# Two stacked residual LoRA linear layers with per-sample adapters and bias

A Trainium2 kernel in raw Bass, and a series of changes to it. Each change is traced through the code, then its result is given.

The kernel adds the identity to both weight matrices, splits its matmul operands into a float32r high part (scalar engine) and a remainder (vector engine), and forms each product from three partial products of those parts. Pass P1 and pass P2 build the merged matrix into MA and MB, and the GT, BP, TR and TB steps build the low-rank factors RG and G. Then sixteen row tiles run over three PSUM banks each from SETS, with a transposed U tile and the factor buffer R adding the adapter terms and the bias. The sync engine issues all loads and stores, and gpsimd fills the constants and clears R. Each engine follows a fixed program list, and one counting semaphore for each engine but sync, read through the positions in pe_at, act_at, dve_at and pool_at, and the DMA semaphores order them.

## The inputs

The reference program's inputs, by name, type and shape:

~~~text
x: float32 [8, 256, 1024]
itok_B_0_2: int32 [8]
itok_B_0_23: int32 [8]
L0_cond_W: float32 [1024, 1024]
L0_cond_lora_A: float32 [5, 1024, 32]
L0_cond_lora_B_w: float32 [1024, 32]
L1_cond_W: float32 [1024, 1024]
L1_cond_b: float32 [1024]
L1_cond_lora_As: float32 [32, 1024, 16]
L1_cond_lora_Bs: float32 [32, 16, 1024]
~~~

## The kernel

This version passes the check below.

~~~python
from contextlib import ExitStack
import concourse.bass as bass
from concourse import mybir
ACT = mybir.ActivationFunctionType
ALU = mybir.AluOpType
BF16 = mybir.dt.bfloat16
F32 = mybir.dt.float32
F32R = mybir.dt.float32r
I32 = mybir.dt.int32
B, T, D, RA, RB, NL, NS = 8, 256, 1024, 32, 16, 5, 32
S0, S1 = 0.5, 2.0
K = D // 128
NT = B * 2
U = RA + RB
CH = 280
MBW = 512 + 2 * U
RW = 2 * D + U
NWARM = 8
class Order:
    def __init__(self, names):
        self.names = list(names)
        self.at = {n: i + 1 for i, n in enumerate(self.names)}
        assert len(self.at) == len(self.names)
def split_pieces(m):
    return [(0, 256), (256, 512), (512, 1024)] if m == 0 else [(0, 1024)]
def early_loads():
    out = []
    for m in range(K):
        out.append(("C0", m, 0))
        for p in range(len(split_pieces(m))):
            out.append(("A", m, p))
        if m == 2:
            out.append(("B0", 0, 0))
        if m == 4:
            out.append(("A1", 0, 0))
        if m >= 4:
            out.append(("C1", 2 * (m - 4), 0))
            out.append(("C1", 2 * (m - 4) + 1, 0))
    out.append(("B1", 0, 0))
    return out
def lora_kernel(nc, xT, w0, w1T, la, lb, las, lbs, bias, i0, i1, out):
    LOADS = early_loads()
    pe_names = (
        [("P1", i) for i in range(K)] + [("GT", c) for c in range(3)] + [("BP", c) for c in range(2)]
        + [("TR", j) for j in range(2)] + [("TB", g, c) for g in range(2) for c in range(2)]
        + [("P2s", m) for m in range(K - 1)] + [("P2", i) for i in range(K)]
    )
    for t in range(NT):
        pe_names += [("U", t), ("UT", t), ("Z1", t), ("Z2", t)]
    pe_at = Order(pe_names).at
    act_prog, dve_prog = [], []
    for kind, m, p in LOADS:
        if kind == "A":
            lo, hi = split_pieces(m)[p]
            if lo <= 128 * m < hi:
                dve_prog.append(("I", kind, m))
        if (kind == "C0" and m < 4) or (kind == "C1" and m >= 4):
            dve_prog.append(("I", kind, m))
        act_prog.append(("H", kind, m, p))
        if kind == "B0":
            act_prog.append(("ZB",))
        dve_prog.append(("L", kind, m, p))
        if kind == "B0":
            dve_prog.append(("LB",))
    for i in range(K):
        act_prog.append(("MH", 0, i))
        dve_prog.append(("ML", 0, i))
    dve_prog += [("TM",)]
    act_prog += [("TMH",), ("GTS", 0), ("GTS", 1)]
    dve_prog += [("TML",), ("GTS", 2)]
    for c in range(2):
        act_prog.append(("BT", c))
        dve_prog.append(("BR", c))
    act_prog += [("BQ", 1), ("BQ", 2), ("BQ", 3)]
    for j in range(2):
        act_prog.append(("GH", j))
        dve_prog.append(("GL", j))
    for g in range(2):
        for c in range(2):
            dve_prog.append(("RG", g, c))
    for g in range(2):
        act_prog.append(("RH", g))
        dve_prog.append(("RL", g))
    act_prog.append(("bH",))
    dve_prog.append(("bL",))
    for h in range(2):
        act_prog.append(("xH", 0, h))
        dve_prog.append(("xL", 0, h))
    def slots(b):
        act_prog.extend([("aH", b), ("gH", b)])
        dve_prog.extend([("aL", b), ("gL", b)])
    slots(0)
    slots(1)
    for i in range(K):
        act_prog.append(("MH", 1, i))
        dve_prog.append(("ML", 1, i))
    for t in range(NT):
        b, h = divmod(t, 2)
        act_prog += [("UH", t), ("ST", t)]
        dve_prog += [("UL", t)]
        if b + 1 < B:
            act_prog.append(("xH", b + 1, h))
            dve_prog.append(("xL", b + 1, h))
            if h == 0 and b >= 1:
                slots(b + 1)
        dve_prog += [("zU", t), ("zO", t)]
        act_prog += [("zF", t)]
        if t == NT - 1:
            dve_prog.append(("zG", t))
    act_at, dve_at = Order(act_prog).at, Order(dve_prog).at
    P2BANK = [3, 4, 1, 2, 5, 6, 7, 0]
    SETS = [(3, 4, 1), (2, 5, 6)]
    TBANK = [7, 0]
    ctx = ExitStack()
    with ctx:
        sem = lambda n: ctx.enter_context(nc.semaphore(n))
        base = -(-nc.sbuf_base // 64) * 64
        arena = ctx.enter_context(nc.sbuf_tensor("arena", [128, (nc.sbuf_usable_end - base) // 4 - 16], F32))
        used = [0]
        def at(name, shape, dt, offset):
            return nc.alloc_sbuf_tensor_at(name, [128] + shape, dt, offset=base + offset)
        def region(size):
            o = used[0]
            used[0] += size
            return o
        ABLK, CBLK = 2144 * 4, 4096
        oA = region(K * ABLK)
        oC1 = region(K * CBLK)
        oCM = region(2 * K * MBW * 4)
        oMA = region(2 * K * 512 * 4)
        oRG = region(16384)
        oB1 = region(8192)
        oGHL = region(8192)
        oS = region(3072)
        oID = region(512)
        oMK = region(64)
        oUS = region(1024)
        assert base + used[0] <= nc.sbuf_usable_end
        A = at("A", [K, 2144], F32R, oA)
        C1 = at("C1", [K, 2, 512], F32R, oC1)
        C0 = at("C0", [K, 2, 512], F32R, oCM)
        MB = at("MB", [2, K, MBW], F32R, oCM)
        gts = at("gts", [D], F32, oCM + 32768)
        ZB = at("ZB", [K, 64], F32R, oCM + 32768 + 4096)
        Rg = at("Rg", [2, D], F32, oCM)
        Brep = at("Brep", [D], F32, oCM + 8192)
        Bt = at("Bt", [D], F32, oCM + 12288)
        braw = at("braw", [D], F32, oCM + 16384)
        bHL = at("bHL", [2, D], F32R, oCM + 20480)
        MA = at("MA", [2, K, 512], F32R, oMA)
        rawA = [at(f"rawA{i}", [D], F32, oMA + 4096 * i) for i in range(4)]
        rawC = [at(f"rawC{i}", [512], F32, oMA + 16384 + 2048 * i) for i in range(4)]
        rawB0 = at("rawB0", [K, RA], F32, oMA + 24576)
        rawA1 = at("rawA1", [B, K, RB], F32, oMA + 25600)
        RG = at("RG", [2, 2, D], F32R, oRG)
        A1 = at("A1", [2, K, B * RB], F32R, oRG)
        rawB1 = at("rawB1", [D], F32, oRG + 8192)
        B1 = at("B1", [2, D], F32R, oB1)
        G = at("G", [2, K, B * RB], F32R, oGHL)
        warm = at("warm", [512], BF16, oGHL)
        Tm = at("Tm", [B, RA], F32, oS)
        THL = at("THL", [2, B, RA], F32R, oS + 1024)
        rawA0 = [at(f"rawA0{i}", [K, RA], F32, oS + 1024 * i) for i in range(2)]
        ST = [at(f"ST{i}", [128], F32R, oS + 2048 + 512 * i) for i in range(2)]
        ident = at("ident", [128], F32, oID)
        mask = at("mask", [B], F32, oMK)
        US = [at(f"US{i}", [128], F32R, oUS + 512 * i) for i in range(2)]
        XHL = [at(f"XHL{i}", [2, K, T], F32R, oA + ABLK * 3 * i) for i in range(2)]
        xraw = [at(f"xraw{i}", [K, T], F32, oA + ABLK * (3 * i + 2)) for i in range(2)]
        zo = [at(f"zo{i}", [D], F32, oA + ABLK * 6 + 4096 * i) for i in range(4)]
        R = [at(f"R{i}", [RW], F32R, oC1 + CBLK * 3 * i) for i in range(2)]
        bank = [ctx.enter_context(nc.psum_tensor(f"bank{i}", [128, 512], F32)) for i in range(8)]
        s_pe, s_act, s_dve = sem("s_pe"), sem("s_act"), sem("s_dve")
        s_pool = sem("s_pool")
        d_A = [sem(f"d_A{i}") for i in range(4)]
        d_A0p = [sem(f"d_A0p{i}") for i in range(3)]
        d_C = [sem(f"d_C{i}") for i in range(4)]
        d_B0, d_A1, d_B1, d_bias = sem("d_lb"), sem("d_las"), sem("d_lbs"), sem("d_bias")
        d_x = [sem(f"d_x{i}") for i in range(2)]
        d_a0 = [sem(f"d_a0{i}") for i in range(2)]
        d_R = [sem(f"d_R{i}") for i in range(2)]
        d_z = [sem(f"d_z{i}") for i in range(4)]
        pool_at = Order(["warm", "id0", "ident", "mk0", "mk1", "mask", "zb", "us0", "us1", "R0", "R1"]).at
        c_index = {}
        for kind, m, _ in LOADS:
            if kind in ("C0", "C1"):
                c_index[kind, m] = len(c_index)
        c_order = sorted(c_index, key=c_index.get)
        def last_a(m):
            return len(split_pieces(m)) - 1
        R_DMAS = {b: (80 if b < 2 else 64) for b in range(B)}
        def r_ready(b):
            return sum(R_DMAS[c] for c in range(b % 2, b + 1, 2))
        block = ctx.enter_context(nc.Block())
        @block.gpsimd
        def _(eng):
            eng.memset(warm[:, :], 0.0).then_inc(s_pool, 1)
            eng.memset(ident[:, :], 0.0).then_inc(s_pool, 1)
            eng.wait_ge(s_pool, pool_at["id0"])
            eng.affine_select(out=ident[:, :], in_=ident[:, :], compare_op=ALU.not_equal, fill=1.0, base=0,
                              pattern=[[-1, 128]], channel_multiplier=1).then_inc(s_pool, 1)
            eng.memset(mask[:, :], S0).then_inc(s_pool, 1)
            eng.wait_ge(s_pool, pool_at["mk0"])
            eng.affine_select(out=mask[:, :], in_=mask[:, :], compare_op=ALU.is_ge, fill=0.0, base=0,
                              pattern=[[-RB, B]], channel_multiplier=1).then_inc(s_pool, 1)
            eng.wait_ge(s_pool, pool_at["mk1"])
            eng.affine_select(out=mask[:, :], in_=mask[:, :], compare_op=ALU.is_ge, fill=0.0, base=RB - 1,
                              pattern=[[RB, B]], channel_multiplier=-1).then_inc(s_pool, 1)
            eng.memset(ZB[:, :, 0:RA].bitcast(F32), 0.0).then_inc(s_pool, 1)
            for i in range(2):
                eng.memset(US[i][:, 0:U].bitcast(F32), 0.0)
                eng.memset(US[i][:, U:U + 1].bitcast(F32), 1.0)
                eng.memset(US[i][:, U + 1:128].bitcast(F32), 0.0).then_inc(s_pool, 1)
            for i in range(2):
                eng.wait_ge(s_pe, pe_at["P2s", 3 * i + 2])
                eng.memset(R[i][:, :].bitcast(F32), 0.0).then_inc(s_pool, 1)
        @block.sync
        def _(eng):
            def load(kind, m, p):
                if kind == "A":
                    lo, hi = split_pieces(m)[p]
                    if m >= 4:
                        eng.wait_ge(s_dve, dve_at["L", "A", m - 4, last_a(m - 4)])
                    s = d_A0p[p] if m == 0 else d_A[m % 4]
                    eng.dma_start(rawA[m % 4][:, lo:hi], w0[128 * m:128 * (m + 1), lo:hi]).then_inc(s, 16)
                elif kind in ("C0", "C1"):
                    n = c_index[kind, m]
                    if n >= 4:
                        k0, m0 = c_order[n - 4]
                        eng.wait_ge(s_dve, dve_at["L", k0, m0, 0])
                    o = 512 * (kind == "C1")
                    eng.dma_start(rawC[n % 4][:, :], w1T[128 * m:128 * (m + 1), o:o + 512]).then_inc(d_C[n % 4], 16)
                elif kind == "B0":
                    eng.dma_start(rawB0[:, :, :], lb).then_inc(d_B0, 16)
                elif kind == "A1":
                    for b in range(B):
                        eng.dma_start(rawA1[:, b, :, :], las[bass.ds(ia1[b], 1), :, :, :].rearrange(
                            "o p k r -> p (o k) r")).then_inc(d_A1, 16)
                elif kind == "B1":
                    for b in range(B):
                        eng.dma_start(rawB1[RB * b:RB * (b + 1), :], lbs[bass.ds(ia1[b], 1), :, :].rearrange(
                            "o r n -> (o r) n")).then_inc(d_B1, 16)
            ia0, ia1 = [], []
            for n, (kind, m, p) in enumerate(LOADS):
                if kind == "A1":
                    for b in range(B):
                        ia1.append(eng.value_load(i1[0:1, b:b + 1], min_val=0, max_val=NS - 1))
                load(kind, m, p)
            for b in range(B):
                ia0.append(eng.value_load(i0[0:1, b:b + 1], min_val=0, max_val=NL - 1))
            def load_a0(b):
                if b >= 2:
                    eng.wait_ge(s_dve, dve_at["aL", b - 2])
                eng.dma_start(rawA0[b % 2][:, :, :], la[bass.ds(ia0[b], 1), :, :, :].rearrange(
                    "o p k r -> p (o k) r")).then_inc(d_a0[b % 2], 16)
            def load_x(b):
                if b >= 2:
                    eng.wait_ge(s_dve, dve_at["xL", b - 2, 1])
                eng.dma_start(xraw[b % 2][:, :, :], xT[b]).then_inc(d_x[b % 2], 16)
            def load_r(b):
                g, q = divmod(b, 4)
                s = d_R[b % 2]
                def move(o, i):
                    eng.dma_start(o.bitcast(F32), i.bitcast(F32)).then_inc(s, 16)
                if b < 2:
                    eng.wait_ge(s_pool, pool_at[f"R{b}"])
                    move(R[b % 2][48:49, 0:2 * D], bHL[0:1, :, :].rearrange("p a n -> p (a n)"))
                else:
                    eng.wait_ge(s_pe, pe_at["Z2", 2 * (b - 2) + 1])
                u = RG[32 * q:32 * q + 32, g, :, :]
                v = B1[RB * b:RB * (b + 1), :, :]
                move(R[b % 2][0:32, 0:2 * D], u.rearrange("p a n -> p (a n)"))
                move(R[b % 2][64:96, 0:D], u[:, 0, :])
                move(R[b % 2][32:48, 0:2 * D], v.rearrange("p a n -> p (a n)"))
                move(R[b % 2][96:112, 0:D], v[:, 0, :])
            def store(t):
                if t < NT - 1:
                    eng.wait_ge(s_act, act_at["zF", t])
                    eng.wait_ge(s_dve, dve_at["zO", t])
                    eng.dma_start(out[128 * t:128 * (t + 1), :], zo[t % 4][:, :]).then_inc(d_z[t % 4], 16)
                else:
                    eng.wait_ge(s_dve, dve_at["zO", t])
                    eng.dma_start(out[128 * t:128 * (t + 1), 512:D], zo[t % 4][:, 512:D]).then_inc(d_z[t % 4], 16)
                    eng.wait_ge(s_act, act_at["zF", t])
                    eng.wait_ge(s_dve, dve_at["zG", t])
                    eng.dma_start(out[128 * t:128 * (t + 1), 0:512], zo[t % 4][:, 0:512]).then_inc(d_z[t % 4], 16)
            eng.wait_ge(s_pe, pe_at["BP", 1])
            eng.dma_start(braw[0:1, :], bias).then_inc(d_bias, 16)
            eng.wait_ge(s_pe, pe_at["TB", 1, 1])
            load_a0(0)
            load_a0(1)
            eng.wait_ge(s_pe, pe_at["P2s", 2])
            load_x(0)
            eng.wait_ge(s_act, act_at["bH",])
            eng.wait_ge(s_dve, dve_at["bL",])
            load_r(0)
            eng.wait_ge(s_pe, pe_at["P2s", 5])
            load_x(1)
            load_r(1)
            for t in range(NT):
                b, h = divmod(t, 2)
                if t >= 1:
                    store(t - 1)
                if h == 0 and b >= 1 and b + 1 < B:
                    load_r(b + 1)
                if h == 0 and b + 2 < B:
                    load_a0(b + 2)
                    load_x(b + 2)
            store(NT - 1)
            for i in range(4):
                eng.wait_ge(d_z[i], 16 * (NT // 4 + (i == (NT - 1) % 4)))
        def parts(kind, m, p):
            if kind == "A":
                lo, hi = split_pieces(m)[p]
                s, v = (d_A0p[p], 16) if m == 0 else (d_A[m % 4], 16 * (m // 4 + (m % 4 != 0)))
                return rawA[m % 4][:, lo:hi], A[:, m, lo:hi], A[:, m, 1088 + lo:1088 + hi], s, v
            if kind in ("C0", "C1"):
                n = c_index[kind, m]
                c = C0 if kind == "C0" else C1
                return rawC[n % 4][:, :], c[:, m, 0, :], c[:, m, 1, :], d_C[n % 4], 16 * (n // 4 + 1)
            if kind == "B0":
                return rawB0[:, :, :], A[:, :, D:D + RA], A[:, :, D + RA:D + 2 * RA], d_B0, 16
            if kind == "A1":
                h, l = (A1[:, x, :, :].rearrange("p k (b r) -> p b k r", b=B) for x in range(2))
                return rawA1[:, :, :, :], h, l, d_A1, 16 * B
            return rawB1[:, :], B1[:, 0, :], B1[:, 1, :], d_B1, 16 * B
        def slot(b, x):
            o = 0 if b % 2 == 0 else U + 512
            return MB[:, x, :, o:o + RA], MB[:, x, :, o + RA:o + U]
        def u_cols(t):
            o = 0 if (t // 2) % 2 == 0 else CH - U
            return slice(o, o + U)
        def z_cols(t):
            if (t // 2) % 2 == 0:
                return slice(U, CH), slice(512, 744), slice(744, D)
            return slice(0, CH - U), slice(792, D), slice(512, 792)
        @block.scalar
        def _(eng):
            def copy(o, i, scale=1.0):
                return eng.activation(o, i, ACT.Copy, scale=scale)
            for op in act_prog:
                k = op[0]
                if k == "H":
                    _, kind, m, p = op
                    raw, h, _, s, v = parts(kind, m, p)
                    eng.wait_ge(s, v)
                    if ("I", kind, m) in dve_at:
                        lo, hi = split_pieces(m)[p] if kind == "A" else (0, 512)
                        if kind != "A" or lo <= 128 * m < hi:
                            eng.wait_ge(s_dve, dve_at["I", kind, m])
                    ins = copy(h, raw, S1 if kind == "B1" else 1.0)
                elif k == "ZB":
                    eng.wait_ge(s_pool, pool_at["zb"])
                    ins = copy(ZB[:, :, RA:2 * RA], rawB0[:, :, :])
                elif k == "MH":
                    _, c, i = op
                    if c == 0:
                        eng.wait_ge(s_pe, pe_at["P1", i])
                        if i == 0:
                            eng.wait_ge(s_dve, dve_at["L", *LOADS[-1]])
                        ins = copy(MA[:, 0, i, :], bank[i][:, :])
                    else:
                        eng.wait_ge(s_pe, pe_at["P2", i])
                        ins = copy(MB[:, 0, i, U:U + 512], bank[P2BANK[i]][:, :])
                elif k == "TMH":
                    eng.wait_ge(s_dve, dve_at["TM",])
                    ins = copy(THL[:, 0, :, :], Tm[:, :, :])
                elif k == "GTS":
                    c = op[1]
                    eng.wait_ge(s_pe, pe_at["GT", c])
                    ins = copy(gts[:, 352 * c:352 * (c + 1)], bank[c][:, 0:352])
                elif k == "BT":
                    c = op[1]
                    eng.wait_ge(s_pe, pe_at["BP", 1])
                    ins = copy(Bt[0:32, 512 * c:512 * (c + 1)], bank[3 + c][32:64, :], S0)
                elif k == "BQ":
                    q = op[1]
                    eng.wait_ge(s_dve, dve_at["BR", 1])
                    ins = copy(Brep[32 * q:32 * q + 32, :], Brep[0:32, :])
                elif k == "GH":
                    j = op[1]
                    eng.wait_ge(s_pe, pe_at["TR", j])
                    ins = copy(G[:, 0, 4 * j:4 * j + 4, :].rearrange("p k n -> p (k n)"), bank[1 + j][:, :])
                elif k == "RH":
                    g = op[1]
                    eng.wait_ge(s_dve, dve_at["RG", g, 1])
                    ins = copy(RG[:, g, 0, :], Rg[:, g, :])
                elif k == "bH":
                    eng.wait_ge(d_bias, 16)
                    ins = copy(bHL[0:1, 0, :], braw[0:1, :])
                elif k == "xH":
                    _, b, h = op
                    if h == 0:
                        eng.wait_ge(d_x[b % 2], 16 * (b // 2 + 1))
                    if b >= 2:
                        eng.wait_ge(s_pe, pe_at["Z2", 2 * (b - 2) + h])
                    elif b == 1:
                        eng.wait_ge(s_pe, pe_at["P2s", 4])
                    ins = copy(XHL[b % 2][:, 0, :, 128 * h:128 * (h + 1)], xraw[b % 2][:, :, 128 * h:128 * (h + 1)])
                elif k == "aH":
                    b = op[1]
                    eng.wait_ge(d_a0[b % 2], 16 * (b // 2 + 1))
                    if b >= 2:
                        eng.wait_ge(s_pe, pe_at["U", 2 * (b - 2) + 1])
                    else:
                        eng.wait_ge(d_R[0], r_ready(0))
                        eng.wait_ge(d_R[1], r_ready(1))
                        eng.wait_ge(s_dve, dve_at["RL", 1])
                    ins = copy(slot(b, 0)[0], rawA0[b % 2][:, :, :])
                elif k == "gH":
                    b = op[1]
                    ins = copy(slot(b, 0)[1], G[:, 0, :, RB * b:RB * (b + 1)].bitcast(F32))
                elif k == "UH":
                    t = op[1]
                    eng.wait_ge(s_pe, pe_at["U", t])
                    if t >= 2:
                        eng.wait_ge(s_pe, pe_at["UT", t - 2])
                    elif t == 0:
                        eng.wait_ge(s_pool, pool_at["us1"])
                    ins = copy(US[t % 2][:, 0:U], bank[SETS[t % 2][0]][:, u_cols(t)])
                elif k == "ST":
                    t = op[1]
                    eng.wait_ge(s_pe, pe_at["UT", t])
                    if t >= 2:
                        eng.wait_ge(s_pe, pe_at["Z2", t - 2])
                    ins = copy(ST[t % 2][:, :], bank[TBANK[t % 2]][:, 0:128])
                elif k == "zF":
                    t = op[1]
                    eng.wait_ge(s_pe, pe_at["Z2", t])
                    if t >= 4:
                        eng.wait_ge(d_z[t % 4], 16 * (t // 4))
                    w = 256 if t == NT - 1 else 512
                    ins = copy(zo[t % 4][:, 0:w], bank[SETS[t % 2][2]][:, 0:w])
                ins.then_inc(s_act, 1)
        @block.vector
        def _(eng):
            def rest(o, i, h):
                return eng.tensor_tensor(o, i, h.bitcast(F32), ALU.subtract)
            eye = ident[:, :]
            for op in dve_prog:
                k = op[0]
                if k == "I":
                    _, kind, m = op
                    p = 0
                    if kind == "A":
                        p = [n for n, (lo, hi) in enumerate(split_pieces(m)) if lo <= 128 * m < hi][0]
                    raw, _, _, s, v = parts(kind, m, p)
                    o = (128 * m - (split_pieces(m)[p][0] if kind == "A" else 0)) % (D if kind == "A" else 512)
                    eng.wait_ge(s, v)
                    eng.wait_ge(s_pool, pool_at["ident"])
                    ins = eng.tensor_tensor(raw[:, o:o + 128], raw[:, o:o + 128], eye, ALU.add)
                elif k == "L":
                    _, kind, m, p = op
                    raw, h, l, s, v = parts(kind, m, p)
                    eng.wait_ge(s_act, act_at["H", kind, m, p])
                    if kind == "B1":
                        ins = eng.scalar_tensor_tensor(out=l, in0=raw, scalar=S1, in1=h.bitcast(F32),
                                                       op0=ALU.mult, op1=ALU.subtract)
                    else:
                        ins = rest(l, raw, h)
                elif k == "LB":
                    ins = rest(A[:, :, 1088 + D:1088 + D + RA], rawB0[:, :, :], A[:, :, D:D + RA])
                elif k == "ML":
                    _, c, i = op
                    eng.wait_ge(s_act, act_at["MH", c, i])
                    if c == 0:
                        ins = rest(MA[:, 1, i, :], bank[i][:, :], MA[:, 0, i, :])
                    else:
                        ins = rest(MB[:, 1, i, U:U + 512], bank[P2BANK[i]][:, :], MB[:, 0, i, U:U + 512])
                elif k == "TM":
                    eng.wait_ge(s_pe, pe_at["GT", 2])
                    eng.wait_ge(s_pool, pool_at["mask"])
                    ins = eng.tensor_tensor(Tm[:, :, :], bank[2][:, 320:352].unsqueeze(1).to_broadcast([128, B, RA]),
                                            mask[:, :].unsqueeze(2).to_broadcast([128, B, RA]), ALU.mult)
                elif k == "TML":
                    eng.wait_ge(s_act, act_at["TMH",])
                    ins = rest(THL[:, 1, :, :], Tm[:, :, :], THL[:, 0, :, :])
                elif k == "GTS":
                    ins = eng.tensor_copy(gts[:, 704:D], bank[2][:, 0:320])
                elif k == "BR":
                    c = op[1]
                    eng.wait_ge(s_act, act_at["BT", c])
                    ins = eng.scalar_tensor_tensor(out=Brep[0:32, 512 * c:512 * (c + 1)], in0=bank[3 + c][0:32, :],
                                                   scalar=S0, in1=Bt[0:32, 512 * c:512 * (c + 1)],
                                                   op0=ALU.mult, op1=ALU.add)
                elif k == "GL":
                    j = op[1]
                    eng.wait_ge(s_act, act_at["GH", j])
                    v = [G[:, x, 4 * j:4 * j + 4, :].rearrange("p k n -> p (k n)") for x in range(2)]
                    ins = rest(v[1], bank[1 + j][:, :], v[0])
                elif k == "RG":
                    _, g, c = op
                    eng.wait_ge(s_pe, pe_at["TB", g, c])
                    eng.wait_ge(s_act, act_at["BQ", 3])
                    ins = eng.tensor_tensor(Rg[:, g, 512 * c:512 * (c + 1)], bank[(5 + 2 * g + c) % 8][:, :],
                                            Brep[:, 512 * c:512 * (c + 1)], ALU.add)
                elif k == "RL":
                    g = op[1]
                    eng.wait_ge(s_act, act_at["RH", g])
                    ins = rest(RG[:, g, 1, :], Rg[:, g, :], RG[:, g, 0, :])
                elif k == "bL":
                    eng.wait_ge(s_act, act_at["bH",])
                    ins = rest(bHL[0:1, 1, :], braw[0:1, :], bHL[0:1, 0, :])
                elif k == "xL":
                    _, b, h = op
                    eng.wait_ge(s_act, act_at["xH", b, h])
                    c = slice(128 * h, 128 * (h + 1))
                    ins = rest(XHL[b % 2][:, 1, :, c], xraw[b % 2][:, :, c], XHL[b % 2][:, 0, :, c])
                elif k == "aL":
                    b = op[1]
                    eng.wait_ge(s_act, act_at["aH", b])
                    ins = rest(slot(b, 1)[0], rawA0[b % 2][:, :, :], slot(b, 0)[0])
                elif k == "gL":
                    b = op[1]
                    ins = eng.tensor_copy(slot(b, 1)[1], G[:, 1, :, RB * b:RB * (b + 1)].bitcast(F32))
                elif k == "UL":
                    t = op[1]
                    eng.wait_ge(s_act, act_at["UH", t])
                    ins = rest(US[t % 2][:, 64:64 + U], bank[SETS[t % 2][0]][:, u_cols(t)], US[t % 2][:, 0:U])
                elif k in ("zU", "zO"):
                    t = op[1]
                    eng.wait_ge(s_pe, pe_at["Z1", t])
                    if t >= 4:
                        eng.wait_ge(d_z[t % 4], 16 * (t // 4))
                    src, du, do = z_cols(t)
                    if k == "zU":
                        ins = eng.tensor_copy(zo[t % 4][:, du], bank[SETS[t % 2][0]][:, src])
                    else:
                        ins = eng.tensor_copy(zo[t % 4][:, do], bank[SETS[t % 2][1]][:, 0:CH])
                elif k == "zG":
                    t = op[1]
                    eng.wait_ge(s_act, act_at["zF", t])
                    ins = eng.tensor_copy(zo[t % 4][:, 256:512], bank[SETS[t % 2][2]][:, 256:512])
                ins.then_inc(s_dve, 1)
        @block.tensor
        def _(eng):
            mm = eng.matmul
            signals = []
            def done(ins, *name):
                signals.append(name)
                ins.then_inc(s_pe, 1)
            eng.wait_ge(s_pool, pool_at["warm"])
            for _ in range(NWARM):
                mm(bank[7][:, :], warm[:, 0:128], warm[:, :], start=True, stop=True)
            AH = lambda m, lo, hi: A[:, m, lo:hi]
            AL = lambda m, lo, hi: A[:, m, 1088 + lo:1088 + hi]
            for m in range(K):
                eng.wait_ge(s_act, act_at["H", "C0", m, 0])
                for i in range(K):
                    c = slice(128 * i, 128 * (i + 1))
                    p = [n for n, (lo, hi) in enumerate(split_pieces(m)) if lo <= 128 * i < hi][0]
                    first = 128 * i == split_pieces(m)[p][0]
                    if first:
                        eng.wait_ge(s_act, act_at["H", "A", m, p])
                    mm(bank[i][:, :], AH(m, c.start, c.stop), C0[:, m, 0, :], start=(m == 0), stop=False)
                    if i == 0:
                        eng.wait_ge(s_dve, dve_at["L", "C0", m, 0])
                    mm(bank[i][:, :], AH(m, c.start, c.stop), C0[:, m, 1, :], start=False, stop=False)
                    if first:
                        eng.wait_ge(s_dve, dve_at["L", "A", m, p])
                    ins = mm(bank[i][:, :], AL(m, c.start, c.stop), C0[:, m, 0, :], start=False, stop=(m == K - 1))
                    if m == K - 1:
                        done(ins, "P1", i)
            eng.wait_ge(s_act, act_at["H", "A1", 0, 0])
            eng.wait_ge(s_dve, dve_at["L", "A1", 0, 0])
            eng.wait_ge(s_dve, dve_at["LB",])
            for c in range(3):
                o = 352 * c
                eng.wait_ge(s_dve, dve_at["ML", 0, c])
                for n, (x, a) in enumerate(((0, AL), (1, AH), (0, AH))):
                    for m in range(K):
                        ins = mm(bank[c][:, 0:352], A1[:, x, m, :], a(m, o, o + 352),
                                 start=(n == 0 and m == 0), stop=(n == 2 and m == K - 1))
                done(ins, "GT", c)
            eng.wait_ge(s_act, act_at["ZB",])
            for c in range(2):
                C = (C0, C1)[c]
                eng.wait_ge(s_dve, dve_at["ML", 0, 3 + c])
                if c == 1:
                    eng.wait_ge(s_dve, dve_at["L", "C1", K - 1, 0])
                for m in range(K):
                    mm(bank[3 + c][0:64, :], A[:, m, D:D + 64], C[:, m, 0, :], start=(m == 0), stop=False)
                    ins = mm(bank[3 + c][0:64, :], ZB[:, m, :], C[:, m, 1, :], start=False, stop=(m == K - 1))
                done(ins, "BP", c)
            eng.wait_ge(s_act, act_at["GTS", 1])
            eng.wait_ge(s_dve, dve_at["GTS", 2])
            for j in range(2):
                for n in range(4):
                    i = 4 * j + n
                    ins = eng.transpose(bank[1 + j][:, 128 * n:128 * (n + 1)], gts[:, 128 * i:128 * (i + 1)], ident[:, :])
                done(ins, "TR", j)
            eng.wait_ge(s_dve, dve_at["TML",])
            eng.wait_ge(s_dve, dve_at["L", "B1", 0, 0])
            eng.wait_ge(s_dve, dve_at["ML", 0, K - 1])
            for g in range(2):
                for c in range(2):
                    bk = bank[(5 + 2 * g + c) % 8]
                    for n, (x, y) in enumerate(((0, 1), (1, 0), (0, 0))):
                        ins = mm(bk[:, :], THL[:, x, 4 * g:4 * g + 4, :].rearrange("p b r -> p (b r)"),
                                 B1[:, y, 512 * c:512 * (c + 1)], start=(n == 0), stop=(n == 2))
                    done(ins, "TB", g, c)
            free = {3: ("BR", 0), 4: ("BR", 1), 1: ("GL", 0), 2: ("GL", 1),
                    5: ("RG", 0, 0), 6: ("RG", 0, 1), 7: ("RG", 1, 0), 0: ("RG", 1, 1)}
            for m in range(K):
                for i in range(K):
                    bk = bank[P2BANK[i]]
                    if m == 0:
                        eng.wait_ge(s_dve, dve_at[free[P2BANK[i]]])
                    c = (128 * i, 128 * (i + 1))
                    mm(bk[:, :], AH(m, *c), C1[:, m, 0, :], start=(m == 0), stop=False)
                    mm(bk[:, :], AH(m, *c), C1[:, m, 1, :], start=False, stop=False)
                    ins = mm(bk[:, :], AL(m, *c), C1[:, m, 0, :], start=False, stop=(m == K - 1))
                    if m == K - 1:
                        done(ins, "P2", i)
                if m < K - 1:
                    done(ins, "P2s", m)
            for t in range(NT):
                b, h = divmod(t, 2)
                even = b % 2 == 0
                bU, bO, bF = (bank[n] for n in SETS[t % 2])
                x = lambda p, k: XHL[b % 2][:, p, k, 128 * h:128 * (h + 1)]
                r = R[b % 2]
                def passes(bk, M, o, w, order, lead=None, before=()):
                    for n, (px, pm) in enumerate(((1, 0), (0, 1), (0, 0))):
                        if n in dict(before):
                            dict(before)[n]()
                        for k in order:
                            if lead is not None:
                                lead(n, k)
                            ins = mm(bk[:, 0:w], x(px, k), M[:, pm, k, o:o + w],
                                     start=(n == 0 and k == order[0]), stop=False, skip_group_check=True)
                    return ins
                def delta(bk, o, w, stop=True):
                    mm(bk[:, 0:w], ST[t % 2][:, :], r[:, D + o:D + o + w], start=False, stop=False,
                       skip_group_check=True)
                    return mm(bk[:, 0:w], ST[t % 2][:, :], r[:, o:o + w], start=False, stop=True,
                              skip_group_check=True)
                def m_ready(n, k):
                    if t == 0 and n == 0:
                        eng.wait_ge(s_act, act_at["MH", 1, k])
                    if t == 0 and n == 1:
                        eng.wait_ge(s_dve, dve_at["ML", 1, k])
                eng.wait_ge(s_dve, dve_at["xL", b, h])
                if h == 0:
                    eng.wait_ge(s_dve, dve_at["gL", b])
                    eng.wait_ge(s_act, act_at["gH", b])
                if t >= 2:
                    eng.wait_ge(s_dve, dve_at["zU", t - 2])
                else:
                    eng.wait_ge(s_dve, dve_at["ML", 1, P2BANK.index(SETS[t][0])])
                ins = passes(bU, MB, 0 if even else MBW - CH, CH, range(K), lead=m_ready)
                done(ins, "U", t)
                if t >= 2:
                    eng.wait_ge(s_dve, dve_at["zO", t - 2])
                else:
                    eng.wait_ge(s_dve, dve_at["ML", 1, P2BANK.index(SETS[t][1])])
                def turn():
                    eng.wait_ge(s_dve, dve_at["UL", t])
                    if t >= 2:
                        eng.wait_ge(s_act, act_at["ST", t - 2])
                    else:
                        eng.wait_ge(s_dve, dve_at["ML", 1, P2BANK.index(TBANK[t])])
                    ins = eng.transpose(bank[TBANK[t % 2]][:, 0:128], US[t % 2][:, :].bitcast(F32), ident[:, :])
                    done(ins, "UT", t)
                passes(bO, MB, CH if even else U, CH, range(K), before=((2, turn),))
                if t >= 2:
                    eng.wait_ge(s_act, act_at["zF", t - 2])
                else:
                    eng.wait_ge(s_dve, dve_at["ML", 1, P2BANK.index(SETS[t][2])])
                def early():
                    eng.wait_ge(s_act, act_at["ST", t])
                    eng.wait_ge(d_R[b % 2], r_ready(b))
                    delta(bU, 464 if even else 792, CH)
                    done(delta(bO, 744 if even else 512, CH), "Z1", t)
                passes(bF, MA, 0, 512, [4, 5, 6, 7, 0, 1, 2, 3], before=((1, early),))
                done(delta(bF, 0, 512), "Z2", t)
            assert signals == [tuple(n) for n in pe_names]
_INS = ["xT", "w0", "w1T", "la", "lb", "las", "lbs", "bias", "i0", "i1"]
def kernel(**inputs):
    import numpy as np
    import concourse.bacc as bacc
    from concourse.bass_utils import run_bass_kernel_spmd
    g = {n: np.asarray(v) for n, v in inputs.items()}
    c = np.ascontiguousarray
    arrays = {
        "xT": c(g["x"].reshape(B, T, K, 128).transpose(0, 3, 2, 1)),
        "w0": c(g["L0_cond_W"]),
        "w1T": c(g["L1_cond_W"].T),
        "la": c(g["L0_cond_lora_A"].reshape(NL, K, 128, RA).transpose(0, 2, 1, 3)),
        "lb": c(g["L0_cond_lora_B_w"].reshape(K, 128, RA).transpose(1, 0, 2)),
        "las": c(g["L1_cond_lora_As"].reshape(NS, K, 128, RB).transpose(0, 2, 1, 3)),
        "lbs": c(g["L1_cond_lora_Bs"]),
        "bias": c(g["L1_cond_b"].reshape(1, D)),
        "i0": c(g["itok_B_0_2"].reshape(1, B)),
        "i1": c(g["itok_B_0_23"].reshape(1, B)),
    }
    nc = bacc.Bacc("TRN2", target_bir_lowering=False, num_devices=1)
    args = [nc.dram_tensor(n, arrays[n].shape, mybir.dt.from_np(arrays[n].dtype), kind="ExternalInput").ap()
            for n in _INS]
    out = nc.dram_tensor("out", (B * T, D), F32, kind="ExternalOutput").ap()
    lora_kernel(nc, *args, out)
    r = run_bass_kernel_spmd(nc, [arrays], core_ids=[0])
    return r.results[0]["out"].reshape(B, T, D)
~~~

## The check

Each version is built for the chip and then run in the instruction-level simulator with its race detector on. The run must end, and the outputs must be finite and agree with the reference within bounds. A version can fail by a data race (a PSUM bank conflict among them), a semaphore race, a deadlock, NaN or inf, wrong values, a read of memory that it has not written, or a refusal by the build. The simulator fills memory that was never written with NaN and refuses most reads of bytes that still belong to an earlier tile.

## Change 1, to the kernel above

~~~diff
--- before.py
+++ after.py
@@ -259,20 +259,18 @@
                 eng.dma_start(xraw[b % 2][:, :, :], xT[b]).then_inc(d_x[b % 2], 16)
             def load_r(b):
                 g, q = divmod(b, 4)
-                s = d_R[b % 2]
-                def move(o, i):
-                    eng.dma_start(o.bitcast(F32), i.bitcast(F32)).then_inc(s, 16)
+                r, s = R[b % 2], d_R[b % 2]
                 if b < 2:
                     eng.wait_ge(s_pool, pool_at[f"R{b}"])
-                    move(R[b % 2][48:49, 0:2 * D], bHL[0:1, :, :].rearrange("p a n -> p (a n)"))
+                    eng.dma_start(r[48:49, 0:2 * D], bHL[0:1, :, :].rearrange("p a n -> p (a n)")).then_inc(s, 16)
                 else:
                     eng.wait_ge(s_pe, pe_at["Z2", 2 * (b - 2) + 1])
                 u = RG[32 * q:32 * q + 32, g, :, :]
                 v = B1[RB * b:RB * (b + 1), :, :]
-                move(R[b % 2][0:32, 0:2 * D], u.rearrange("p a n -> p (a n)"))
-                move(R[b % 2][64:96, 0:D], u[:, 0, :])
-                move(R[b % 2][32:48, 0:2 * D], v.rearrange("p a n -> p (a n)"))
-                move(R[b % 2][96:112, 0:D], v[:, 0, :])
+                eng.dma_start(r[0:32, 0:2 * D], u.rearrange("p a n -> p (a n)")).then_inc(s, 16)
+                eng.dma_start(r[64:96, 0:D], u[:, 0, :]).then_inc(s, 16)
+                eng.dma_start(r[32:48, 0:2 * D], v.rearrange("p a n -> p (a n)")).then_inc(s, 16)
+                eng.dma_start(r[96:112, 0:D], v[:, 0, :]).then_inc(s, 16)
             def store(t):
                 if t < NT - 1:
                     eng.wait_ge(s_act, act_at["zF", t])
@@ -646,14 +644,14 @@
                     eng.wait_ge(s_act, act_at["gH", b])
                 if t >= 2:
                     eng.wait_ge(s_dve, dve_at["zU", t - 2])
-                else:
-                    eng.wait_ge(s_dve, dve_at["ML", 1, P2BANK.index(SETS[t][0])])
+                elif t == 1:
+                    eng.wait_ge(s_dve, dve_at["ML", 1, P2BANK.index(SETS[1][0])])
                 ins = passes(bU, MB, 0 if even else MBW - CH, CH, range(K), lead=m_ready)
                 done(ins, "U", t)
                 if t >= 2:
                     eng.wait_ge(s_dve, dve_at["zO", t - 2])
-                else:
-                    eng.wait_ge(s_dve, dve_at["ML", 1, P2BANK.index(SETS[t][1])])
+                elif t == 1:
+                    eng.wait_ge(s_dve, dve_at["ML", 1, P2BANK.index(SETS[1][1])])
                 def turn():
                     eng.wait_ge(s_dve, dve_at["UL", t])
                     if t >= 2:
@@ -665,8 +663,8 @@
                 passes(bO, MB, CH if even else U, CH, range(K), before=((2, turn),))
                 if t >= 2:
                     eng.wait_ge(s_act, act_at["zF", t - 2])
-                else:
-                    eng.wait_ge(s_dve, dve_at["ML", 1, P2BANK.index(SETS[t][2])])
+                elif t == 1:
+                    eng.wait_ge(s_dve, dve_at["ML", 1, P2BANK.index(SETS[1][2])])
                 def early():
                     eng.wait_ge(s_act, act_at["ST", t])
                     eng.wait_ge(d_R[b % 2], r_ready(b))
~~~

The change has load_r copy F32R views directly, without the bitcasts to F32, and keeps the three ML waits before the bU, bO and bF passes only at t == 1. Two things are to be checked: whether eng.sync may issue a dma_start from an F32R source into the F32R buffer R, and whether at t == 0 the vector engine's ML reads of bank[3], bank[4] and bank[1] precede the matmuls that overwrite them.

`load_r(0)` runs inside `@block.sync`, so the sync engine issues its copies. The first is `eng.dma_start(r[48:49, 0:2 * D], bHL[0:1, :, :].rearrange("p a n -> p (a n)")).then_inc(s, 16)`. `bHL` and `R` are both declared `F32R`, and without a bitcast both operands keep that dtype. The Trainium skill page "DMA: Bandwidth & Descriptors" says that a float32r source is read as float32, so a float32r destination always casts, that a casting DMA must come from GpSimd, and that the build enforces this. Equal dtypes on the two sides do not make it a plain copy.

At t == 0, `m_ready` waits at n == 0 only for `("MH", 1, k)`. The increment of `("MH", 1, 0)` releases both the vector read of bank[3] and the first bU matmul, so that pair is unordered, a second fault. The n == 1 waits reach `("ML", 1, 7)` before bO and bF, so bank[4] and bank[1] are safe. The copy is met first, because it is refused while the program is being built.

Verdict: the build refuses it.

Result: the version was refused by the build.

~~~text
ValueError: only gpsimd can initiate dmas that cast (dtypes that differ, or float32r to float32r), but attempted to cast in_=AP(tensor=SBTensorHandle(name='bHL_59', shape=VecI64([128, 2, 1024]), dtype=dt.float32r, base_partition=0, manual_sbuf_range=(138368, 146560), manual_base_name='bHL', donated_from=None), offset=0, ap=[[2048, 1], [1, 2048]], const_val=None, runtime_checks=(), dep_tracking_offset=None) to out=AP(tensor=SBTensorHandle(name='R0_95', shape=VecI64([128, 2096]), dtype=dt.float32r, base_partition=0, manual_sbuf_range=(85120, 93504), manual_base_name='R0', donated_from=None), offset=100608, ap=[[2096, 1], [1, 2048]], const_val=None, runtime_checks=(), dep_tracking_offset=None)
  line 699, in kernel: lora_kernel(nc, *args, out)
  line 217, in lora_kernel: @block.sync
  line 294, in _: load_r(0)
[cut]
~~~

## Change 2, to the kernel above

~~~diff
--- before.py
+++ after.py
@@ -646,8 +646,8 @@
                     eng.wait_ge(s_act, act_at["gH", b])
                 if t >= 2:
                     eng.wait_ge(s_dve, dve_at["zU", t - 2])
-                else:
-                    eng.wait_ge(s_dve, dve_at["ML", 1, P2BANK.index(SETS[t][0])])
+                elif t == 1:
+                    eng.wait_ge(s_dve, dve_at["ML", 1, P2BANK.index(SETS[1][0])])
                 ins = passes(bU, MB, 0 if even else MBW - CH, CH, range(K), lead=m_ready)
                 done(ins, "U", t)
                 if t >= 2:
~~~

The change keeps the s_dve wait on ML before the bU pass at t == 1 and removes it at t == 0. Two things are to be checked: whether at t == 0 ("ML", 1, 0) has finished reading bank[3] before the first bU matmul writes it, and whether the m_ready waits order both halves of MB before the bU matmuls that read them.

`SETS[0][0]` is 3 and `P2BANK.index(3)` is 0, so `("ML", 1, 0)` is the vector read of bank[3]; it starts after `eng.wait_ge(s_act, act_at["MH", c, i])`. Before its first bU matmul the tensor engine waits for `("xL", 0, 0)`, `("gL", 0)`, `("gH", 0)` and, in `m_ready` at n == 0, `("MH", 1, 0)`. In `dve_prog`, `("gL", 0)` is followed by `("aL", 1)`, `("gL", 1)` and `("ML", 1, 0)`, so the s_dve value reached stops three entries short. One scalar increment releases both the read of bank[3] and the matmul that writes it. The first wait on `("ML", 1, 0)` stands at n == 1, after eight matmuls into the bank.

For MB, the n == 0 matmuls read half 0 after `("MH", 1, k)`, and the n == 1 matmuls read half 1 after `("ML", 1, k)`. The 48 slot columns are covered by `("gH", 0)` and `("gL", 0)`. The operands are ordered, but the destination bank is not. The Trainium skill page "PSUM — Partial Sum Buffer" says the hardware does not arbitrate such accesses, so vector read and tensor write can collide.

Verdict: it fails with a data race.

Result: the version failed with a data race.

~~~text
PsumBankConflict: PSUM bank conflict (core 0): PE WRITE(bank3) and the earlier DVE READ(bank3) both use PSUM bank 3, partitions 0-31, and nothing orders them: the earlier instruction is DVE instruction #75 and engine PE is only synchronized with DVE instructions through #72. Two engines may not access one 2048-byte PSUM bank within the same 32-partition quadrant at the same time, reads included and whether or not their bytes overlap (here partitions 0-127 on DVE and 0-127 on PE): the bank is one single-ported RAM per partition and the hardware does not arbitrate. On trn2 the NEFF runs to completion and NRT reports TRAINIUM_NC_ERROR_TYPE_PSUM_COLLISION (NRT_EXEC_COMPLETED_WITH_ERR, code 1004), a colliding read can return corrupted data and a colliding Activation or DVE write is mostly dropped; measured for every pairing of a PE write, an Activation read or write and a DVE read or write in one block, clean across quadrants and across banks. Order the two with a semaphore wait, or put them on different banks. (neuron-cc's scheduler fences such pairs, in a pass concourse does not run; Tile serializes the accesses to each PSUM bank.)
[cut]
~~~

## Change 3, to the kernel above

~~~diff
--- before.py
+++ after.py
@@ -289,14 +289,14 @@
             eng.wait_ge(s_pe, pe_at["TB", 1, 1])
             load_a0(0)
             load_a0(1)
-            eng.wait_ge(s_pe, pe_at["P2s", 2])
-            load_x(0)
             eng.wait_ge(s_act, act_at["bH",])
             eng.wait_ge(s_dve, dve_at["bL",])
             load_r(0)
-            eng.wait_ge(s_pe, pe_at["P2s", 5])
+            load_r(1)
+            eng.wait_ge(s_pe, pe_at["P2s", 2])
+            load_x(0)
+            eng.wait_ge(s_pe, pe_at["P2s", 3])
             load_x(1)
-            load_r(1)
             for t in range(NT):
                 b, h = divmod(t, 2)
                 if t >= 1:
~~~

The change moves load_r(0) and load_r(1) ahead of load_x(0) and load_x(1) on the sync queue, and load_x(1) now follows a wait on P2s 3 instead of P2s 5. Two things are to be checked: whether every matmul that reads the block of A under xraw[1] has finished before load_x(1) writes it, and whether the s_pool wait in load_r(1) can be met without anything that load_x(0) supplies.

`xraw[1]` starts at `oA + ABLK * (3 * i + 2)` with i = 1, which is block 5 of A, and its 8192 bytes fit in that block's 8576. The last readers there are the P2 matmuls of m = 5, and P2s 3 closes only m = 3. Ahead of `load_x(1)`, however, stands `load_r(1)` with `eng.wait_ge(s_pool, pool_at[f"R{b}"])`. That R1 increment comes from the memset behind `eng.wait_ge(s_pe, pe_at["P2s", 3 * i + 2])`, which is P2s 5. The Trainium skill page "DMA: Bandwidth & Descriptors" places semaphore waits on the issuing sequencer before dispatch, and matmuls complete in program order, so GT, BP and P2 m = 5 have finished reading block 5.

P2s 5 needs the tensor engine to pass the `free` waits, whose latest entry is `("RG", 1, 1)`. In `dve_prog` that entry precedes `("xL", 0, 0)`, and the BT, BQ and GH entries feeding it precede `("xH", 0, 0)` in `act_prog`. The entries `("bH",)` and `("bL",)` also come first. The scalar engine may park at `("xH", 0, 0)` while the tensor engine reaches P2s 5, so no circle forms through `load_x(0)`.

Verdict: it passes the check.

Result: the version passed the check.

## Change 4, on top of change 3

~~~diff
--- before.py
+++ after.py
@@ -48,14 +48,15 @@
     for t in range(NT):
         pe_names += [("U", t), ("UT", t), ("Z1", t), ("Z2", t)]
     pe_at = Order(pe_names).at
-    act_prog, dve_prog = [], []
-    for kind, m, p in LOADS:
+    def identity(kind, m, p):
         if kind == "A":
             lo, hi = split_pieces(m)[p]
-            if lo <= 128 * m < hi:
-                dve_prog.append(("I", kind, m))
-        if (kind == "C0" and m < 4) or (kind == "C1" and m >= 4):
-            dve_prog.append(("I", kind, m))
+            return [("I", kind, m)] if lo <= 128 * m < hi else []
+        return [("I", kind, m)] if (kind, m < 4) in (("C0", True), ("C1", False)) else []
+    act_prog, dve_prog = [("TAB",)], [("WM",)] + identity(*LOADS[0])
+    for n, (kind, m, p) in enumerate(LOADS):
+        if n + 1 < len(LOADS):
+            dve_prog += identity(*LOADS[n + 1])
         act_prog.append(("H", kind, m, p))
         if kind == "B0":
             act_prog.append(("ZB",))
@@ -71,7 +72,7 @@
     for c in range(2):
         act_prog.append(("BT", c))
         dve_prog.append(("BR", c))
-    act_prog += [("BQ", 1), ("BQ", 2), ("BQ", 3)]
+        act_prog += [("BQ", c, q) for q in (1, 2, 3)]
     for j in range(2):
         act_prog.append(("GH", j))
         dve_prog.append(("GL", j))
@@ -83,14 +84,14 @@
         dve_prog.append(("RL", g))
     act_prog.append(("bH",))
     dve_prog.append(("bL",))
-    for h in range(2):
-        act_prog.append(("xH", 0, h))
-        dve_prog.append(("xL", 0, h))
     def slots(b):
         act_prog.extend([("aH", b), ("gH", b)])
         dve_prog.extend([("aL", b), ("gL", b)])
     slots(0)
     slots(1)
+    for h in range(2):
+        act_prog.append(("xH", 0, h))
+        dve_prog.append(("xL", 0, h))
     for i in range(K):
         act_prog.append(("MH", 1, i))
         dve_prog.append(("ML", 1, i))
@@ -158,6 +159,7 @@
         B1 = at("B1", [2, D], F32R, oB1)
         G = at("G", [2, K, B * RB], F32R, oGHL)
         warm = at("warm", [512], BF16, oGHL)
+        scrap = at("scrap", [16], F32, oGHL + 1024)
         Tm = at("Tm", [B, RA], F32, oS)
         THL = at("THL", [2, B, RA], F32R, oS + 1024)
         rawA0 = [at(f"rawA0{i}", [K, RA], F32, oS + 1024 * i) for i in range(2)]
@@ -194,7 +196,6 @@
         block = ctx.enter_context(nc.Block())
         @block.gpsimd
         def _(eng):
-            eng.memset(warm[:, :], 0.0).then_inc(s_pool, 1)
             eng.memset(ident[:, :], 0.0).then_inc(s_pool, 1)
             eng.wait_ge(s_pool, pool_at["id0"])
             eng.affine_select(out=ident[:, :], in_=ident[:, :], compare_op=ALU.not_equal, fill=1.0, base=0,
@@ -212,7 +213,7 @@
                 eng.memset(US[i][:, U:U + 1].bitcast(F32), 1.0)
                 eng.memset(US[i][:, U + 1:128].bitcast(F32), 0.0).then_inc(s_pool, 1)
             for i in range(2):
-                eng.wait_ge(s_pe, pe_at["P2s", 3 * i + 2])
+                eng.wait_ge(s_pe, pe_at["P2s", i])
                 eng.memset(R[i][:, :].bitcast(F32), 0.0).then_inc(s_pool, 1)
         @block.sync
         def _(eng):
@@ -340,7 +341,10 @@
                 return eng.activation(o, i, ACT.Copy, scale=scale)
             for op in act_prog:
                 k = op[0]
-                if k == "H":
+                if k == "TAB":
+                    eng.wait_ge(s_dve, dve_at["WM",])
+                    ins = copy(scrap[:, 8:16], scrap[:, 0:8])
+                elif k == "H":
                     _, kind, m, p = op
                     raw, h, _, s, v = parts(kind, m, p)
                     eng.wait_ge(s, v)
@@ -371,12 +375,13 @@
                     ins = copy(gts[:, 352 * c:352 * (c + 1)], bank[c][:, 0:352])
                 elif k == "BT":
                     c = op[1]
-                    eng.wait_ge(s_pe, pe_at["BP", 1])
+                    eng.wait_ge(s_pe, pe_at["BP", c])
                     ins = copy(Bt[0:32, 512 * c:512 * (c + 1)], bank[3 + c][32:64, :], S0)
                 elif k == "BQ":
-                    q = op[1]
-                    eng.wait_ge(s_dve, dve_at["BR", 1])
-                    ins = copy(Brep[32 * q:32 * q + 32, :], Brep[0:32, :])
+                    _, c, q = op
+                    n = slice(512 * c, 512 * (c + 1))
+                    eng.wait_ge(s_dve, dve_at["BR", c])
+                    ins = copy(Brep[32 * q:32 * q + 32, n], Brep[0:32, n])
                 elif k == "GH":
                     j = op[1]
                     eng.wait_ge(s_pe, pe_at["TR", j])
@@ -394,8 +399,10 @@
                         eng.wait_ge(d_x[b % 2], 16 * (b // 2 + 1))
                     if b >= 2:
                         eng.wait_ge(s_pe, pe_at["Z2", 2 * (b - 2) + h])
-                    elif b == 1:
-                        eng.wait_ge(s_pe, pe_at["P2s", 4])
+                    elif b == 0:
+                        eng.wait_ge(s_pe, pe_at["P2s", 3])
+                    else:
+                        eng.wait_ge(s_pe, pe_at["P2", K - 1])
                     ins = copy(XHL[b % 2][:, 0, :, 128 * h:128 * (h + 1)], xraw[b % 2][:, :, 128 * h:128 * (h + 1)])
                 elif k == "aH":
                     b = op[1]
@@ -439,7 +446,10 @@
             eye = ident[:, :]
             for op in dve_prog:
                 k = op[0]
-                if k == "I":
+                if k == "WM":
+                    eng.memset(scrap[:, :], 0.0)
+                    ins = eng.memset(warm[:, :], 0.0)
+                elif k == "I":
                     _, kind, m = op
                     p = 0
                     if kind == "A":
@@ -491,7 +501,7 @@
                 elif k == "RG":
                     _, g, c = op
                     eng.wait_ge(s_pe, pe_at["TB", g, c])
-                    eng.wait_ge(s_act, act_at["BQ", 3])
+                    eng.wait_ge(s_act, act_at["BQ", c, 3])
                     ins = eng.tensor_tensor(Rg[:, g, 512 * c:512 * (c + 1)], bank[(5 + 2 * g + c) % 8][:, :],
                                             Brep[:, 512 * c:512 * (c + 1)], ALU.add)
                 elif k == "RL":
@@ -539,7 +549,7 @@
             def done(ins, *name):
                 signals.append(name)
                 ins.then_inc(s_pe, 1)
-            eng.wait_ge(s_pool, pool_at["warm"])
+            eng.wait_ge(s_dve, dve_at["WM",])
             for _ in range(NWARM):
                 mm(bank[7][:, :], warm[:, 0:128], warm[:, :], start=True, stop=True)
             AH = lambda m, lo, hi: A[:, m, lo:hi]
~~~

The change moves the warm memset to the vector engine, adds an early activation on scrap, reorders identity adds, Brep copies and x splits, and starts the R memsets after P2s 0 and P2s 1. Two things are to be checked: whether s_pool's increments still match the values in pool_at, and whether the R memsets and load_x(1) write only after the last reads of the C1 and A blocks beneath.

The `pool_at` list still begins "warm", "id0", "ident", so these are 1, 2 and 3, and every `then_inc(s_pool, 1)` stands in `@block.gpsimd`. There the memset of `ident` now brings s_pool to 1, and `eng.wait_ge(s_pool, pool_at["id0"])` needs 2. The next increment belongs to the `affine_select` behind that wait, so gpsimd waits for itself. The vector engine finishes `("WM",)`, s_dve is 1, and `("I", "C0", 0)` waits for s_pool 3. The scalar engine finishes `("TAB",)`, s_act is 1, and `("H", "C0", 0, 0)` waits for s_dve 2. After the warm-up the tensor engine waits for s_act 2. Sync stops before load `("C0", 4, 0)`, waiting for `("L", "C0", 0, 0)` at s_dve 4. All five are parked.

A second fault lies behind. `R[0]` covers C1 blocks 0, 1 and 192 bytes of 2, and `R[1]` blocks 3, 4 and 192 bytes of 5, yet their memsets follow P2s 0 and 1. With R1 that early, `load_x(1)` follows only P2s 3 and can overwrite A block 5 ahead of m = 5. Gpsimd never gets that far.

Verdict: it deadlocks.

Result: the version deadlocked.

~~~text
DeadlockException: Deadlock detected!
simulate(): machine quiescent with 7 timeline(s) still parked — deadlock:
  Core 0: PL waits for an instruction of its own.
  Core 0: PL is stuck at I-105 (RegisterMove, just before kernel.py:201): s_pool (Sem103) is 1 and must be >= 2. PL I-103 (TensorScalarAffineSelect, kernel.py:201) would add 1, but comes 2 instructions after this wait, on the same engine; 8 more instructions would add to it.
  Core 0: PE is stuck at I-1305 (EventSemaphore, just before kernel.py:565): s_act (Sem101) is 1 and must be >= 2. ACT I-588 (Activation, kernel.py:341) would add 1, but ACT is stuck at it; 141 more instructions would add to it.
[cut]
~~~
